# Attention scores computed two head groups at a time, with both groups held side by side in the score banks

A Trainium2 kernel in raw Bass, reviewed for correctness before it was run.

## The reference

~~~python
import numpy as np
import jax
import jax.numpy as jnp
def _softmax(x, axis=-1):
    return jax.nn.softmax(x, axis=axis)
def _gelu(x):
    return jax.nn.gelu(x, approximate=True)
def _silu(x):
    return jax.nn.silu(x)
def _sigmoid(x):
    return jax.nn.sigmoid(x)
def _layernorm(x, axis=-1, eps=1e-05):
    m = jnp.mean(x, axis=axis, keepdims=True)
    v = jnp.var(x, axis=axis, keepdims=True)
    return (x - m) / jnp.sqrt(v + eps)
def _scatter_add(tgt, idx, src, axis=0):
    return tgt.at[idx].add(src)
def _segment_sum(src, seg, n):
    return jax.ops.segment_sum(src, seg, n)
kernel_name = 'mk_xattn_ffn_d1_seqx_r8_f7d4ae'
def setup_inputs(seed: int=0):
    np.random.seed(seed)
    _w = jnp.asarray
    def _rec_inputs():
        import jax
        import jax.numpy as jnp
        _rk = jax.random.key(seed)
        x = -0.0002928 + 1 * jax.random.normal(jax.random.fold_in(_rk, 1), (64, 128, 128), jnp.float32)
        _lenS = 128 - jax.random.randint(jax.random.fold_in(_rk, 7), (64,), 0, max(1, 128 // 4) + 1, jnp.int32)
        _lenS2 = 120 - jax.random.randint(jax.random.fold_in(_rk, 8), (64,), 0, max(1, 120 // 4) + 1, jnp.int32)
        _ctx_1024P = jax.random.normal(jax.random.fold_in(_rk, 11), (64, 16, 128), jnp.float32)
        _ctx_1024c = jax.random.dirichlet(jax.random.fold_in(_rk, 511), 0.3 * jnp.ones((16,), jnp.float32), (64, 120))
        _ctx_1024t = jnp.einsum('bsk,bkd->bsd', _ctx_1024c, _ctx_1024P)
        _ctx_1024t = _ctx_1024t * jax.lax.rsqrt(jnp.mean(jnp.square(_ctx_1024t)) + 1e-12) * 0.953939
        ctx_1024 = -1.39393e-06 + 0.999914 * (_ctx_1024t + 0.3 * jax.random.normal(jax.random.fold_in(_rk, 611), (64, 120, 128), jnp.float32))
        fside_1x1xSxS2_0 = 0.000675642 + 1.00031 * jax.random.normal(jax.random.fold_in(_rk, 12), (1, 1, 128, 120), jnp.float32)
        return (x, ctx_1024, fside_1x1xSxS2_0)
    x, ctx_1024, fside_1x1xSxS2_0 = _rec_inputs()
    def _L0_xattn_setup():
        import jax, jax.numpy as jnp
        import numpy as np
        D_MODEL = 128
        N_HEAD = 16
        D_KEY = 64
        D_VALUE = 64
        def _split_heads(x, n_head, d_head):
            B, S, _ = x.shape
            return x.reshape(B, S, n_head, d_head).transpose(0, 2, 1, 3)
        key = jax.random.key(seed)
        ks = jax.random.split(key, 8)
        B, S = (2, 256)
        queries = jax.random.normal(ks[0], (B, S, D_MODEL), dtype=jnp.float32)
        keys = jax.random.normal(ks[1], (B, S, D_MODEL), dtype=jnp.float32)
        values = jax.random.normal(ks[2], (B, S, D_MODEL), dtype=jnp.float32)
        attn_bias = jax.random.normal(ks[3], (1, 1, S, S), dtype=jnp.float32)
        s = 1.0 / np.sqrt(D_MODEL)
        Wq = jax.random.normal(ks[4], (N_HEAD * D_KEY, D_MODEL), dtype=jnp.float32) * s
        Wk = jax.random.normal(ks[5], (N_HEAD * D_KEY, D_MODEL), dtype=jnp.float32) * s
        Wv = jax.random.normal(ks[6], (N_HEAD * D_VALUE, D_MODEL), dtype=jnp.float32) * s
        Wp = jax.random.normal(ks[7], (D_MODEL, N_HEAD * D_VALUE), dtype=jnp.float32) * s
        return {'queries': queries, 'keys': keys, 'values': values, 'attn_bias': attn_bias, 'Wq': Wq, 'Wk': Wk, 'Wv': Wv, 'Wp': Wp}
    _L0_xattn_all = _L0_xattn_setup()
    _L0_xattn_in = {k: v for k, v in _L0_xattn_all.items() if k in ('Wq', 'Wk', 'Wv', 'Wp')}
    del _L0_xattn_all
    def _L0_ffn_setup():
        import jax, jax.numpy as jnp
        import numpy as np
        CAPACITY = 2
        B, S, D, E, I = (4, 512, 128, 8, 512)
        key = jax.random.key(seed)
        k0, k1, k2, k3, k4 = jax.random.split(key, 5)
        x = jax.random.normal(k0, (B, S, D), dtype=jnp.float32)
        gate_w = jax.random.normal(k1, (E, D), dtype=jnp.float32) * 0.006
        w_gate = jax.random.normal(k2, (E, I, D), dtype=jnp.float32) * (1.0 / np.sqrt(D))
        w_up = jax.random.normal(k3, (E, I, D), dtype=jnp.float32) * (1.0 / np.sqrt(D))
        w_down = jax.random.normal(k4, (E, D, I), dtype=jnp.float32) * (1.0 / np.sqrt(I))
        return {'x': x, 'gate_w': gate_w, 'w_gate': w_gate, 'w_up': w_up, 'w_down': w_down}
    _L0_ffn_all = _L0_ffn_setup()
    _L0_ffn_in = {k: v for k, v in _L0_ffn_all.items() if k in ('gate_w', 'w_gate', 'w_up', 'w_down')}
    del _L0_ffn_all
    return {'x': x, 'ctx_1024': ctx_1024, 'fside_1x1xSxS2_0': fside_1x1xSxS2_0, 'L0_xattn_Wq': _L0_xattn_in['Wq'], 'L0_xattn_Wk': _L0_xattn_in['Wk'], 'L0_xattn_Wv': _L0_xattn_in['Wv'], 'L0_xattn_Wp': _L0_xattn_in['Wp'], 'L0_ffn_gate_w': _L0_ffn_in['gate_w'], 'L0_ffn_w_gate': _L0_ffn_in['w_gate'], 'L0_ffn_w_up': _L0_ffn_in['w_up'], 'L0_ffn_w_down': _L0_ffn_in['w_down']}
def reference(x, ctx_1024, fside_1x1xSxS2_0, L0_xattn_Wq, L0_xattn_Wk, L0_xattn_Wv, L0_xattn_Wp, L0_ffn_gate_w, L0_ffn_w_gate, L0_ffn_w_up, L0_ffn_w_down):
    import jax
    import jax.numpy as jnp
    def _L0_xattn_ref(queries, keys, values, attn_bias, Wq, Wk, Wv, Wp):
        import jax, jax.numpy as jnp
        import numpy as np
        D_MODEL = 128
        N_HEAD = 16
        D_KEY = 64
        D_VALUE = 64
        def _split_heads(x, n_head, d_head):
            B, S, _ = x.shape
            return x.reshape(B, S, n_head, d_head).transpose(0, 2, 1, 3)
        q = _split_heads(queries @ Wq.T, N_HEAD, D_KEY)
        k = _split_heads(keys @ Wk.T, N_HEAD, D_KEY)
        v = _split_heads(values @ Wv.T, N_HEAD, D_VALUE)
        scores = jnp.einsum('bhqd,bhkd->bhqk', q, k) * D_MODEL ** (-0.5) + attn_bias
        weights = jax.nn.softmax(scores, axis=-1)
        out = jnp.einsum('bhqk,bhkd->bhqd', weights, v)
        B, H, Sq, Dv = out.shape
        out = out.transpose(0, 2, 1, 3).reshape(B, Sq, H * Dv)
        return out @ Wp.T
    def _L0_ffn_ref(x, gate_w, w_gate, w_up, w_down):
        import jax, jax.numpy as jnp
        import numpy as np
        CAPACITY = 2
        B, S, D = x.shape
        E = gate_w.shape[0]
        k = S // E * CAPACITY
        logits = jnp.einsum('bsd,ed->bse', x, gate_w)
        affinity = jax.nn.softmax(logits, axis=-1)
        affinity = jnp.transpose(affinity, (0, 2, 1))
        gating, idx = jax.lax.top_k(affinity, k)
        bidx = jnp.arange(B)[:, None, None]
        x_in = x[bidx, idx]
        h = jax.nn.silu(jnp.einsum('bekd,eid->beki', x_in, w_gate)) * jnp.einsum('bekd,eid->beki', x_in, w_up)
        x_e = jnp.einsum('beki,edi->bekd', h, w_down)
        out = jnp.zeros_like(x).at[bidx, idx].add(gating[..., None] * x_e)
        return out
    x = x + _L0_xattn_ref(_layernorm(x, axis=-1), ctx_1024, ctx_1024, fside_1x1xSxS2_0, L0_xattn_Wq, L0_xattn_Wk, L0_xattn_Wv, L0_xattn_Wp)
    x = x + _L0_ffn_ref(_layernorm(x, axis=-1), L0_ffn_gate_w, L0_ffn_w_gate, L0_ffn_w_up, L0_ffn_w_down)
    return x
_drawn_inputs = setup_inputs
def setup_inputs(seed=0):
    import zlib
    import numpy as np
    out = dict(_drawn_inputs(seed))
    spreads = {}
    factors = {}
    for name, (base, spread) in spreads.items():
        noise = np.random.default_rng([zlib.crc32(name.encode()), seed]).standard_normal(out[name].shape)
        drawn = base * np.exp(spread * noise) if base else spread * noise
        out[name] = jnp.asarray(drawn.astype(out[name].dtype))
    for name, factor in factors.items():
        out[name] = (out[name] * factor).astype(out[name].dtype)
    return out
~~~

## The kernel before

This version passed the check below.

Parts that the change does not touch are left out, as marked.

~~~python
from contextlib import ExitStack
import concourse.bass as bass
from concourse import mybir
ALU = mybir.AluOpType
ACT = mybir.ActivationFunctionType
AX = mybir.AxisListType.X
F32 = mybir.dt.float32
F16 = mybir.dt.float16
U32 = mybir.dt.uint32
EPS = 1e-5
WSCALE = 16.0
FRONT = 5
DRAIN = 4
PV_LAG = 4
TURN_LAG = PV_LAG + 1
PROJ_LAG = PV_LAG + 2
def cross_attention_moe_kernel(nc, x, ctx_t, bias, wqkv_t, wp_t, gate_t, ffn_w, out):
    S, B, D = x.shape
    K = ctx_t.shape[2]
    HD = wqkv_t.shape[1] // 3
    PAIRS = wp_t.shape[1]
    H = 2 * PAIRS
    DH = HD // H
    GROUPS = 4
    GH = H // GROUPS
    GP = PAIRS // GROUPS
    E = gate_t.shape[1]
    I = ffn_w.shape[1] // (3 * E)
    CAP = S // E * 2
    WCH = ffn_w.shape[1] // B
    SCORE = float(D) ** -0.5 / (WSCALE * WSCALE)
    assert S == 128 and D == 128 and DH == 64 and B % 16 == 0 and CAP == 32
    QK = GP * (S + K)
    OW = DH + 1
    with ExitStack() as ctx:
        def sb(name, shape, dt):
            return ctx.enter_context(nc.sbuf_tensor(name, shape, dt))
        def sem(name):
            return ctx.enter_context(nc.semaphore(name))
# ... lines 40 to 53 left out
def attention(nc, v):
    x, ctx_t, bias, wqkv_t, wp_t, gate_t, ffn_w = (v[n] for n in (
        "x", "ctx_t", "bias", "wqkv_t", "wp_t", "gate_t", "ffn_w"))
    S, B, D, K, HD, H, DH, E = (v[n] for n in ("S", "B", "D", "K", "HD", "H", "DH", "E"))
    PAIRS, GROUPS, GH, GP, WCH, SCORE, QK, OW = (v[n] for n in (
        "PAIRS", "GROUPS", "GH", "GP", "WCH", "SCORE", "QK", "OW"))
    x_sb, xg_hi, xg_lo, ffn_hi, ffn_lo, logits, ident, ident_h, iota, gate_sb = (v[n] for n in (
        "x_sb", "xg_hi", "xg_lo", "ffn_hi", "ffn_lo", "logits", "ident", "ident_h", "iota", "gate_sb"))
    with ExitStack() as ctx:
        def sb(name, shape, dt):
            return ctx.enter_context(nc.sbuf_tensor(name, shape, dt))
        def two(name, shape, dt):
            return [sb(f"{name}{i}", shape, dt) for i in range(2)]
        def bank(name):
            return ctx.enter_context(nc.psum_tensor(name, [128, 512], F32))
        sem = v["sem"]
        w_hi = sb("w_hi", [D, 3 * HD], F16)
        w_lo = sb("w_lo", [D, 3 * HD], F16)
        wp_sb = sb("wp_sb", [2 * DH, PAIRS, D], F32)
        bias_sb = sb("bias_sb", [S, K], F32)
        half = sb("half", [128, 2], F32)
# ... lines 75 to 88 left out
        x2T = sb("x2T", [D, S], F32)
        qk = two("qk", [128, GROUPS, QK], F32)
        v_hi = two("v_hi", [128, H, OW], F16)
        v_lo = two("v_lo", [128, H, DH], F16)
        neg = two("neg", [S, GH, K], F32)
        negmax = two("negmax", [S, GH], F32)
        probs = two("probs", [S, GH, K], F32)
        p_parts = [sb(f"p_parts{i}", [S, 2, GH, 128], F16) for i in range(GROUPS)]
        pT = [sb(f"pT{i}", [128, 2 * GH, S], F16) for i in range(GROUPS)]
        rsum = sb("rsum", [S, GH], F32)
        o_sb = two("o_sb", [S, GH, DH], F32)
        oT = two("oT", [2 * DH, GP, S], F32)
        w_f = sb("w_f", [D, 3 * HD], F32)
        bk_s = [bank("bk_s0"), bank("bk_s1")]
        bk_a, bk_b, bk_o, bk_x, bk_y, bk_m = (bank(n) for n in ("bk_a", "bk_b", "bk_o", "bk_x", "bk_y", "bk_m"))
        xn_turned, x2_turned, gate_out = bk_m[:, 0:128].bitcast(F16), bk_m[:, 128:256], bk_m[:, 256:256 + E]
        loaded_wv, loaded_wq, loaded_wk = sem("loaded_wv"), sem("loaded_wq"), sem("loaded_wk")
        loaded_b, loaded_xc, loaded_ffn = sem("loaded_b"), sem("loaded_xc"), sem("loaded_ffn")
        weight_parts = ((loaded_wq, slice(0, HD)), (loaded_wk, slice(HD, 2 * HD)), (loaded_wv, slice(2 * HD, 3 * HD)))
        const_ready = sem("const_ready")
        ident_h_ready = sem("ident_h_ready")
# ... lines 110 to 118 left out
        xn_parts_ready, xT_ready, x2T_ready = sem("xn_parts_ready"), sem("xT_ready"), sem("x2T_ready")
        qk_written, qk_ready = sem("qk_written"), sem("qk_ready")
        v_written, v_hi_ready, v_lo_ready = sem("v_written"), sem("v_hi_ready"), sem("v_lo_ready")
        scores_written, neg_ready, probs_ready = sem("scores_written"), sem("neg_ready"), sem("probs_ready")
        p_hi_ready, p_lo_ready = sem("p_hi_ready"), sem("p_lo_ready")
        pT_moved = [sem(f"pT_moved{i}") for i in range(GROUPS)]
# ... lines 125 to 137 left out
        def alone(eng):
            eng.nop(nofuse=True)
        def slots(eng, slot, end=last, loop_end=loop_end, first=first):
            for t in range(first, FRONT):
# ... lines 142 to 193 left out
        def _(pool):
# ... lines 195 to 198 left out
            for i in range(2):
                pool.memset(v_hi[i][:, :, DH:OW], 1.0).then_inc(const_ready, 1)
            for i in range(GROUPS):
                pool.memset(p_parts[i][:, :, :, K:], 0.0).then_inc(const_ready, 1)
# ... lines 203 to 205 left out
            pool.iota(iota[:, :], pattern=[[1, 128]], base=0, channel_multiplier=0,
                      allow_small_or_imprecise_dtypes=True).then_inc(const_ready, 1)
            pool.wait_ge(const_ready, 11)
            pool.tensor_copy(ident_h[:, :], ident[:, :]).then_inc(ident_h_ready, 1)
# ... lines 210 to 217 left out
            def slot(t, par):
                c = chain(t)
                at = slice(t * WCH, (t + 1) * WCH) if isinstance(t, int) else bass.ds(t * WCH, WCH)
                i = (par + 1) % 2
                upper_parts(t - 1, GROUPS - 1)
# ... lines 223 to 235 left out
                    alone(pool)
                    pool.tensor_copy(ctx_hi[i][:, :], ctx_f[i][:, :]).then_inc(pool_chain, 1)
                if live(t):
                    if some(t):
                        pool.wait_ge(ffnw_ready, t)
                    pool.wait_ge(loaded_ffn, (t + 1) * 16)
                    alone(pool)
                    pool.tensor_scalar(wsc[:, :], wst[par][:, :], WSCALE, None, ALU.mult).then_inc(pool_chain, 1)
                upper_parts(t, 0)
                if live(t + 1):
                    pool.wait_ge(pool_chain, c[1])
                    pool.tensor_tensor(ctx_lo[i][:, :], ctx_f[i][:, :], ctx_hi[i][:, :],
                                       ALU.subtract).then_inc(ctx_ready, 1)
                    pool.wait_ge(xn_ready, t + 2)
                    if some(t + 1):
                        pool.wait_ge(xT_written, t + 1)
                    alone(pool)
                    pool.tensor_copy(xn_hi[:, :], xn[:, :]).then_inc(pool_chain, 1)
                    pool.wait_ge(pool_chain, c[3])
                    pool.tensor_tensor(xn_lo[:, :], xn[:, :], xn_hi[:, :], ALU.subtract).then_inc(xn_parts_ready, 1)
                upper_parts(t, 1)
                if live(t):
                    pool.wait_ge(pool_chain, c[2])
                    alone(pool)
                    pool.tensor_copy(ffn_hi[:, at], wsc[:, :]).then_inc(pool_chain, 1)
                if live(t - 4):
                    pool.wait_ge(xn2_ready, t - 3)
                    alone(pool)
                    pool.tensor_copy(xg_hi[:, t - 4, :], xn2[:, :]).then_inc(pool_chain, 1)
                upper_parts(t, 2)
                if live(t):
                    pool.wait_ge(pool_chain, c[4])
                    pool.tensor_tensor(ffn_lo[:, at], wsc[:, :], ffn_hi[:, at], ALU.subtract).then_inc(ffnw_ready, 1)
                if live(t - 4):
                    pool.wait_ge(pool_chain, c[5])
                    pool.tensor_tensor(xg_lo[:, t - 4, :], xn2[:, :], xg_hi[:, t - 4, :],
                                       ALU.subtract).then_inc(xg_ready, 1)
            def chain(t):
                def before(lag, each):
                    return each * (t - lag) if not isinstance(t, int) else each * min(max(t - lag, 0), B)
                c = 1 + (t + 1) + before(-1, 2) + before(0, 2) + before(4, 1)
                out = [c + 1]
                for batch in (t + 1, t, t + 1, t, t - 4):
                    out.append(out[-1] + (1 if live(batch) else 0))
                return out
            slots(pool, slot)
        @block.scalar
        def _(act):
            for loaded_part, at in weight_parts:
                act.dma_start(w_f[:, at], wqkv_t[:, at]).then_inc(loaded_part, 16)
            act.dma_start(bias_sb[:, :], bias).then_inc(loaded_b, 16)
            act.dma_start(wp_sb[:, :, :], wp_t).then_inc(loaded_b, 16)
            act.dma_start(gate_sb[:, :], gate_t).then_inc(loaded_b, 16)
            for loaded_part, at in weight_parts:
                act.wait_ge(loaded_part, 16)
                nc.scalar.activation(w_hi[:, at], w_f[:, at], ACT.Copy, scale=WSCALE).then_inc(w_hi_ready, 1)
            def step(t, par, g):
                n = 4 * (t - 1) + g
                tw, gw, pw = (t, g - 1, par) if g else (t - 1, GROUPS - 1, (par + 1) % 2)
                b4, g4 = behind(t, g, PROJ_LAG)
                if live(b4):
                    act.wait_ge(oT_written, 4 * b4 + g4 + 1)
                    if some(4 * b4 + g4 - 1):
                        act.wait_ge(proj_written, 4 * b4 + g4 - 1)
                    nc.scalar.copy(oT[g4 % 2][:, :, :].rearrange("p a b -> p (a b)"),
                                   bk_x[:, 0:GP * S]).then_inc(oT_ready, 1)
                if live(tw):
                    act.wait_ge(qk_written, 4 * tw + gw + 1)
                    if some(4 * (tw - 2) + gw + 1):
                        act.wait_ge(scores_written, 4 * (tw - 2) + gw + 1)
                    nc.scalar.copy(qk[pw][:, gw, :], bk_a[:, 0:QK]).then_inc(qk_ready, 1)
                    act.wait_ge(v_written, 4 * tw + gw + 1)
                    if some(4 * (tw - 2) + gw + 1):
                        act.wait_ge(pv_written, 4 * (tw - 2) + gw + 1)
                    nc.scalar.copy(v_hi[pw][0:K, GH * gw:GH * (gw + 1), 0:DH],
                                   bk_b[0:K, 0:GH * DH].rearrange("p (a b) -> p a b", a=GH)).then_inc(v_hi_ready, 1)
                if gw == 2:
                    if live(tw - 4):
                        act.wait_ge(x2T_written, tw - 3)
                    if live(tw + 1):
                        act.wait_ge(xT_written, tw + 2)
                        if some(4 * tw):
                            act.wait_ge(qk_written, 4 * tw)
                        nc.scalar.copy(xT[(pw + 1) % 2][:, :, :].rearrange("p a b -> p (a b)"),
                                       xn_turned).then_inc(xT_ready, 1)
                    if live(tw - 4):
                        if some(tw - 4):
                            act.wait_ge(logits_written, tw - 4)
                        nc.scalar.copy(x2T[:, :], x2_turned).then_inc(x2T_ready, 1)
                if gw == GROUPS - 1 and live(tw - 4):
                    act.wait_ge(logits_written, tw - 3)
                    nc.scalar.copy(logits[:, tw - 4, :], gate_out).then_inc(logits_ready, 1)
                if live(t - 1):
                    act.wait_ge(neg_ready, n + 1)
                    if some(n - 1):
                        act.wait_ge(p_lo_ready, n - 1)
                    for i in range(GH):
                        e = nc.scalar.activation(probs[g % 2][:, i, :], neg[g % 2][:, i, :], ACT.Exp,
                                                 bias=negmax[g % 2][:, i:i + 1], scale=-1.0)
                    e.then_inc(probs_ready, 1)
            slots(act, lambda t, par: [step(t, par, g) for g in range(GROUPS)])
            step(last, last % 2, 0)
        @block.vector
        def _(dve):
            dve.wait_ge(const_ready, 11)
            def step(t, par, g):
                n = 4 * (t - 1) + g
                tw, gw, pw = (t, g - 1, par) if g else (t - 1, GROUPS - 1, (par + 1) % 2)
                if live(t - 1):
                    dve.wait_ge(scores_written, n + 1)
                    if some(n - 1):
                        dve.wait_ge(probs_ready, n - 1)
                    alone(dve)
                    for i in range(GH):
                        r = nc.vector.tensor_tensor_reduce(
                            out=neg[g % 2][:, i, :], in0=bk_s[i % 2][:, (i // 2) * K:(i // 2 + 1) * K],
                            in1=bias_sb[:, :], scale=-SCORE, scalar=3.0e38, op0=ALU.add, op1=ALU.min,
                            accum_out=negmax[g % 2][:, i:i + 1])
                    r.then_inc(neg_ready, 1)
                if live(tw):
                    dve.wait_ge(v_hi_ready, 4 * tw + gw + 1)
                    at = slice(GH * gw, GH * (gw + 1))
                    nc.vector.tensor_tensor(v_lo[pw][0:K, at, :], bk_b[0:K, 0:GH * DH].rearrange("p (a b) -> p a b", a=GH),
                                            v_hi[pw][0:K, at, 0:DH], ALU.subtract).then_inc(v_lo_ready, 1)
                b2, g2 = behind(t, g, PV_LAG)
                if live(b2):
                    dve.wait_ge(pv_written, 4 * b2 + g2 + 1)
                    if some(4 * b2 + g2):
                        dve.wait_ge(o_ready, 4 * b2 + g2)
                    o = bk_o[:, 0:GH * OW].rearrange("p (a b) -> p a b", a=GH)
                    nc.vector.reciprocal(rsum[:, :], o[:, :, DH]).then_inc(rsum_ready, 1)
                if g == (PROJ_LAG + 3) % GROUPS and live(t - 3):
                    dve.wait_ge(proj_written, 4 * (t - 3) + 4)
                    nc.vector.tensor_tensor(x_sb[:, t - 3, :], x_sb[:, t - 3, :], bk_y[:, 0:D],
                                            ALU.add).then_inc(x1_ready, 1)
                if g == 0 and live(t + 1):
                    dve.wait_ge(loaded_xc, (t + 2) * 32)
                    if some(t + 1):
                        dve.wait_ge(stats_ready, t + 1)
                    alone(dve)
                    nc.vector.bn_stats(stats[:, 0, :], x_sb[:, t + 1, :]).then_inc(x_stats_ready, 1)
                if live(b2):
                    dve.wait_ge(rsum_ready, 4 * b2 + g2 + 1)
                    if some(4 * b2 + g2 - 1):
                        dve.wait_ge(oT_written, 4 * b2 + g2 - 1)
                    nc.vector.scalar_tensor_tensor(
                        out=o_sb[g2 % 2][:, :, :], in0=o[:, :, 0:DH], scalar=1.0 / WSCALE,
                        in1=rsum[:, :].rearrange("p (a b) -> p a b", b=1).to_broadcast([S, GH, DH]),
                        op0=ALU.mult, op1=ALU.mult).then_inc(o_ready, 1)
                if g == (PROJ_LAG + 3) % GROUPS and live(t - 3):
                    dve.wait_ge(x1_ready, t - 2)
                    alone(dve)
                    nc.vector.bn_stats(stats[:, 1, :], x_sb[:, t - 3, :]).then_inc(x1_stats_ready, 1)
                if g == 1 and live(t + 1):
                    dve.wait_ge(rstd_ready, t + 2)
                    if some(t + 1):
                        dve.wait_ge(xn_parts_ready, t + 1)
                    nc.vector.tensor_scalar(xn[:, :], x_sb[:, t + 1, :], mv[:, 0, 0:1], rstd[:, 0:1],
                                            ALU.subtract, ALU.mult).then_inc(xn_ready, 1)
                if g == 0:
                    if live(t + 1):
                        dve.wait_ge(x_stats_ready, t + 2)
                    if live(t - 4):
                        dve.wait_ge(x1_stats_ready, t - 3)
                        if some(t - 4):
                            dve.wait_ge(xn2_ready, t - 4)
                    if some(t + 1):
                        dve.wait_ge(rstd_ready, t + 1)
                    alone(dve)
                    for k in [k for k, b in ((0, t + 1), (1, t - 4)) if live(b)]:
                        a = nc.vector.bn_aggr(mv[:, k, :], stats[:, k, :])
                    a.then_inc(stats_ready, 1)
                b1, g1 = behind(t, g, 1)
                if live(b1):
                    dve.wait_ge(p_hi_ready, 4 * b1 + g1 + 1)
                    nc.vector.tensor_tensor(p_parts[g1][:, 1, :, 0:K], probs[g1 % 2][:, :, :],
                                            p_parts[g1][:, 0, :, 0:K], ALU.subtract).then_inc(p_lo_ready, 1)
                if g == 1 and live(t - 4):
                    dve.wait_ge(rstd_ready, t + 2)
                    if some(t - 4):
                        dve.wait_ge(x2T_written, t - 4)
                    if some(t - 4):
                        dve.wait_ge(xg_ready, t - 4)
                    nc.vector.tensor_scalar(xn2[:, :], x_sb[:, t - 4, :], mv[:, 1, 0:1], rstd[:, 1:2],
                                            ALU.subtract, ALU.mult).then_inc(xn2_ready, 1)
            def slot(t, par):
                for g in range(GROUPS):
                    step(t, par, g)
            slot(first, first % 2)
            for i in range(3):
                at = weight_parts[i][1]
                dve.wait_ge(w_hi_ready, i + 1)
                nc.vector.scalar_tensor_tensor(out=w_lo[:, at], in0=w_f[:, at], scalar=WSCALE, in1=w_hi[:, at],
                                               op0=ALU.mult, op1=ALU.subtract).then_inc(w_ready, 1)
            dve.wait_ge(loaded_b, 48)
            nc.vector.tensor_scalar(bias_sb[:, :], bias_sb[:, :], 1.0 / SCORE, None,
                                    ALU.mult).then_inc(bias_ready, 1)
            dve.wait_ge(bias_ready, 1)
            slots(dve, slot, first=first + 1)
        @block.tensor
        def _(pe):
            pe.wait_ge(const_ready, 11)
            pe.wait_ge(ident_h_ready, 1)
            def product(out, lhs, rhs, **kw):
                (lh, ll), (rh, rl) = lhs, rhs
                nc.tensor.matmul(out, lh, rh, start=True, stop=False)
                nc.tensor.matmul(out, ll, rh, start=False, stop=False)
                return nc.tensor.matmul(out, lh, rl, start=False, stop=True)
            def step(t, par, g):
                n = 4 * (t - 1) + g
                if live(t - 1):
                    p1 = (par + 1) % 2
                    pe.wait_ge(qk_ready, n + 1)
                    if some(n):
                        pe.wait_ge(neg_ready, n)
                    for j in range(GP):
                        for h in range(2):
                            r = slice(DH * h, DH * (h + 1))
                            m = nc.tensor.matmul(bk_s[h][:, j * K:(j + 1) * K], qk[p1][r, g, j * S:(j + 1) * S],
                                                 qk[p1][r, g, GP * S + j * K:GP * S + (j + 1) * K],
                                                 start=True, stop=True)
                    m.then_inc(scores_written, 1)
                b2, g2 = behind(t, g, PV_LAG)
                if live(b2):
                    p2 = par
                    pe.wait_ge(pT_moved[g2], 16 * (b2 + 1))
                    pe.wait_ge(v_lo_ready, 4 * b2 + g2 + 1)
                    if some(4 * b2 + g2):
                        pe.wait_ge(o_ready, 4 * b2 + g2)
                    for i in range(GH):
                        h = GH * g2 + i
                        ph, pl = pT[g2][0:K, i, :], pT[g2][0:K, GH + i, :]
                        nc.tensor.matmul(bk_o[:, i * OW:(i + 1) * OW], ph, v_hi[p2][0:K, h, :], start=True, stop=False)
                        nc.tensor.matmul(bk_o[:, i * OW:i * OW + DH], ph, v_lo[p2][0:K, h, :], start=False, stop=False)
                        m = nc.tensor.matmul(bk_o[:, i * OW:(i + 1) * OW], pl, v_hi[p2][0:K, h, :], start=False, stop=True)
                    m.then_inc(pv_written, 1)
                b3, g3 = behind(t, g, TURN_LAG)
                if live(b3):
                    pe.wait_ge(o_ready, 4 * b3 + g3 + 1)
                    if some(4 * b3 + g3):
                        pe.wait_ge(oT_ready, 4 * b3 + g3)
                    for j in range(GP):
                        m = nc.tensor.transpose(bk_x[:, j * S:(j + 1) * S],
                                                o_sb[g3 % 2][:, 2 * j:2 * j + 2, :].rearrange("p a b -> p (a b)"),
                                                ident[:, :])
                    m.then_inc(oT_written, 1)
                b4, g4 = behind(t, g, PROJ_LAG)
                if live(b4):
                    if isinstance(b4, int) and b4 + g4 == 0:
                        pe.wait_ge(loaded_b, 48)
                    pe.wait_ge(oT_ready, 4 * b4 + g4 + 1)
                    if g4 == 0:
                        if some(b4):
                            pe.wait_ge(x1_ready, b4)
                    for j in range(GP):
                        m = nc.tensor.matmul(bk_y[:, 0:D], oT[g4 % 2][:, j, :], wp_sb[:, GP * g4 + j, :],
                                             start=(g4 == 0 and j == 0), stop=(g4 == GROUPS - 1 and j == GP - 1))
                    m.then_inc(proj_written, 1)
                cT = ctx_hi[par][:, :], ctx_lo[par][:, :]
                if live(t):
                    if g == 0:
                        if isinstance(t, int) and t == 0:
                            pe.wait_ge(w_ready, 2)
                        pe.wait_ge(xT_ready, t + 1)
                        pe.wait_ge(ctx_ready, t + 1)
                    if some(4 * t + g):
                        pe.wait_ge(qk_ready, 4 * t + g)
                    xp = xT[par][:, 0, :], xT[par][:, 1, :]
                    for j in range(GP):
                        for base, at, wide, r in ((0, j * S, S, xp), (HD, GP * S + j * K, K, cT)):
                            c = base + 2 * DH * (GP * g + j)
                            w = w_hi[:, c:c + 2 * DH], w_lo[:, c:c + 2 * DH]
                            m = product(bk_a[:, at:at + wide], w, r)
                    m.then_inc(qk_written, 1)
                if g == 2:
                    if some(upto(t - 4)):
                        pe.wait_ge(logits_ready, upto(t - 4))
                    if live(t) and some(t + 1):
                        pe.wait_ge(xT_ready, t + 1)
                    if live(t - 4):
                        if some(t - 4):
                            pe.wait_ge(x2T_ready, t - 4)
                        pe.wait_ge(xn2_ready, t - 3)
                        nc.tensor.transpose(x2_turned, xn2[:, :], ident[:, :]).then_inc(x2T_written, 1)
                    if live(t + 1):
                        pe.wait_ge(xn_parts_ready, t + 2)
                        nc.tensor.transpose(xn_turned[:, 0:S], xn_hi[:, :], ident_h[:, :])
                        nc.tensor.transpose(xn_turned[:, S:2 * S], xn_lo[:, :], ident_h[:, :]).then_inc(xT_written, 1)
                if g == GROUPS - 1 and live(t - 4):
                    pe.wait_ge(x2T_ready, t - 3)
                    if live(t + 1):
                        pe.wait_ge(xT_ready, t + 2)
                    nc.tensor.matmul(gate_out, x2T[:, :], gate_sb[:, :],
                                     start=True, stop=True).then_inc(logits_written, 1)
                if live(t):
                    if isinstance(t, int) and t == 0 and g == 0:
                        pe.wait_ge(w_ready, 3)
                    if some(4 * t + g):
                        pe.wait_ge(v_lo_ready, 4 * t + g)
                    c = 2 * HD + GH * DH * g
                    product(bk_b[0:K, 0:GH * DH], cT, (w_hi[:, c:c + GH * DH], w_lo[:, c:c + GH * DH])
                            ).then_inc(v_written, 1)
            slots(pe, lambda t, par: [step(t, par, g) for g in range(GROUPS)])
def routing(nc, v, scratch, bk_aff, bk_idx):
    S, B, E, CAP = (v[n] for n in ("S", "B", "E", "CAP"))
    logits, ident, pick, gain, sem = (v[n] for n in ("logits", "ident", "pick", "gain", "sem"))
    R = B // 16
    used = [0]
    def part(*shape):
        size = 1
        for n in shape:
            size *= n
        used[0] += size
        names = "abcd"[:len(shape)]
        dims = dict(zip(names, shape))
        flat = scratch[:, used[0] - size:used[0]]
        if len(shape) == 1:
            return flat
        return flat.rearrange(f"p ({' '.join(names)}) -> p {' '.join(names)}", **dims)
    top, total, share = part(B), part(B), part(B)
    shifted, weights = part(B, E), part(B, E)
    aff = part(R, 4, 4, E)
    affT = part(R, S)
    vals, idx_f, idx_g, vals_T = (part(R, CAP) for _ in range(4))
    idx = part(R, CAP).bitcast(U32)
    regroup = part(4, 4, 4, E // 4)
    exp_ready, aff_ready, aff_written, chain = (sem(n) for n in (
        "exp_ready", "aff_ready", "aff_written", "routing_chain"))
    shifted_ready, regroup_ready = sem("shifted_ready"), sem("regroup_ready")
    idx_ready, idx_written = sem("idx_ready"), sem("idx_written")
    count = [0]
    flat = lambda a: a.rearrange("p a b -> p (a b)")
    def done(dve, instruction):
        count[0] += 1
        instruction.then_inc(chain, 1)
        dve.wait_ge(chain, count[0])
    def take(dve, k, first, end):
        at, back = slice(8 * k, 8 * (k + 1)), end - first - 1
        for r in range(first, end):
            if k:
# ... lines 576 to 587 left out
    def regrouped(pe, call, first, end):
        pe.wait_ge(idx_ready, call)
        nc.tensor.matmul(bk_idx[:, CAP * first:CAP * end], regroup.rearrange("p a b c d -> p (a b c d)"),
                         flat(idx_f[:, first:end, :]), start=True, stop=True).then_inc(idx_written, 1)
    def tokens(dve, call, first, end):
        quads = slice(4 * first, 4 * end)
        dve.wait_ge(chain, count[0])
        nc.vector.tensor_copy(idx_f[:, first:end, :], idx[:, first:end, :]).then_inc(idx_ready, 1)
# ... lines 596 to 602 left out
    with nc.Block() as block:
# ... lines 604 to 608 left out
        def _(pool):
# ... lines 610 to 613 left out
            g.then_inc(regroup_ready, 1)
        @block.tensor
        def _(pe):
            pe.wait_ge(aff_ready, 1)
            for r in range(R):
                m = nc.tensor.transpose(bk_aff[:, S * r:S * (r + 1)], aff[:, r, :, :, :].rearrange("p a b c -> p (a b c)"),
                                        ident[:, :])
            m.then_inc(aff_written, 1)
# ... lines 622 to 624 left out
        def _(dve):
# ... lines 626 to 632 left out
            for r in range(R):
                at = slice(16 * r, 16 * (r + 1))
                a = nc.vector.tensor_tensor(
                    aff[:, r, :, :, :].rearrange("p q j e -> p j q e"),
# ... lines 637 to 645 left out
def experts(nc, v):
    S, B, D, E, I, CAP = (v[n] for n in ("S", "B", "D", "E", "I", "CAP"))
    x_sb, xg_hi, xg_lo, ffn_hi, ffn_lo, ident_h, iota, pick, gain, out, sem = (v[n] for n in (
        "x_sb", "xg_hi", "xg_lo", "ffn_hi", "ffn_lo", "ident_h", "iota", "pick", "gain", "out", "sem"))
    R = B // 16
    M = 4
    T = M * 4 * CAP
    IC = I // 128
    UP, DOWN = E * I, 2 * E * I
    with ExitStack() as ctx:
        def sb(name, shape, dt):
            return ctx.enter_context(nc.sbuf_tensor(name, shape, dt))
        def two(name, shape, dt):
            return [sb(f"{name}{i}", shape, dt) for i in range(2)]
        def bank(name, dt=F32):
            return ctx.enter_context(nc.psum_tensor(name, [128, 2048 // mybir.dt.size(dt)], dt))
# ... lines 662 to 690 left out
        def rounds(eng, step):
# ... lines 692 to 698 left out
            if R > 2:
                with eng.Fori(1, R - 1, 1) as r:
                    one(r, True, True)
            if R > 1:
                one(R - 1, False, True)
        def quad_of(e, odd):
            if isinstance(e, int):
# ... lines 706 to 710 left out
        def _(sp):
            def move(r, e):
                sp.wait_ge(y_lo_ready, E * r + e + 1)
                sp.nop(nofuse=True)
                if e == 0:
                    if some(M * r):
                        sp.wait_ge(scatter_written, M * r)
                to = slice(CAP * (e % 4), CAP * (e % 4 + 1))
                for q in range(4):
                    sp.dma_start(y_all[to, e // 4, q, :, :, :], y[CAP * q:CAP * (q + 1), :, :, :]).then_inc(y_moved, 16)
            def store(r, m):
                sp.wait_ge(out_ready, M * r + m + 1)
                sp.nop(nofuse=True)
                b = 16 * r + 4 * m
                at = bass.ds(b, 4) if not isinstance(b, int) else slice(b, b + 4)
                sp.dma_start(out[:, at, :], x_sb[:, at, :]).then_inc(stored, 16)
            def one(r, stores):
# ... lines 728 to 732 left out
            with sp.Fori(1, R, 1) as r:
                one(r, True)
            for m in range(M):
                store(R - 1, m)
            sp.wait_ge(stored, 16 * R * M)
        @block.tensor
        def _(pe):
            def turn(r1, m):
# ... lines 741 to 744 left out
                for i in range(E):
                    t = nc.tensor.transpose(bk_h[:, i * 128:(i + 1) * 128], hot_t[:, i, :], ident_h[:, :])
                t.then_inc(hot_written, 1)
            def gather(r1, m, q, ahead=False):
# ... lines 749 to 754 left out
                G = E // 4
                rhs = (hot_ahead[m % 2] if ahead else hot)[:, G * q:G * (q + 1), :].rearrange("p a b -> p (a b)")
                b = 16 * r1 + 4 * m + q
                nc.tensor.matmul(bk[:, 0:E * CAP], xg_hi[:, b, :], rhs, start=True, stop=True)
                nc.tensor.matmul(bk[:, E * CAP:2 * E * CAP], xg_lo[:, b, :], rhs,
                                 start=True, stop=True).then_inc(gather_written, 1)
            def projections(r, e, n, ic):
                k = IC * n + ic
# ... lines 763 to 765 left out
                for bk, written, free, base in ((bk_g, gate_written, silu_ready, 0), (bk_u, up_written, hid_f_ready, UP)):
# ... lines 767 to 772 left out
                    hi, lo = x_in[:, par, 0, e, :], x_in[:, par, 1, e, :]
                    nc.tensor.matmul(o, ffn_hi[:, at], hi, start=True, stop=False)
                    nc.tensor.matmul(o, ffn_lo[:, at], hi, start=False, stop=False)
                    nc.tensor.matmul(o, ffn_hi[:, at], lo, start=False, stop=True).then_inc(written, 1)
            def down(n, e, par):
                pe.wait_ge(hid_lo_ready, IC * (n + 1))
                if some(n):
                    pe.wait_ge(y_f_ready, n)
                for m in range(M):
                    for ic in range(IC):
                        at = bass.ds(DOWN + e * I + ic * D, D)
                        o = bk_y[:, m * D:(m + 1) * D]
                        hh, hl = (hid[i][par][:, ic, m * 128:(m + 1) * 128] for i in range(2))
                        nc.tensor.matmul(o, hh, ffn_hi[:, at], start=ic == 0, stop=False)
                        nc.tensor.matmul(o, hl, ffn_hi[:, at], start=False, stop=False)
                        t = nc.tensor.matmul(o, hh, ffn_lo[:, at], start=False, stop=ic == IC - 1)
                t.then_inc(down_written, 1)
            def scatter(r, m, bk, groups=range(E // 4)):
                G = E // 4
# ... lines 792 to 798 left out
                for q in range(4):
                    first, last = whole or q == 0, whole or q == 3
                    for g in groups:
                        for i in range(2):
                            t = nc.tensor.matmul(bk[:, q * D:(q + 1) * D], back[:, m, G * q + g, :],
                                                 y_all[:, g, q, i, m, :], start=first and g + i == 0,
                                                 stop=last and g == G - 1 and i == 1)
# ... lines 806 to 839 left out
            for m in range(M):
                for q in range(4):
                    gather(0, m, q, True)
                    if q == 1 and m < M - 1:
                        turn(0, m + 1)
# ... lines 845 to 854 left out
        def _(act):
# ... lines 856 to 905 left out
            for m in range(M):
                for q in range(4):
                    x_in_part(0, m, q, True)
            rounds(act, step)
            hid_hi(E * R - 1, IC - 1, 1)
# ... lines 911 to 935 left out
        def _(dve):
# ... lines 937 to 1004 left out
            for m in range(M):
                hot_columns(0, m, True)
                if m < M - 1:
                    hot_rows(0, m + 1)
# ... lines 1009 to 1016 left out
def kernel(x, ctx_1024, fside_1x1xSxS2_0, L0_xattn_Wq, L0_xattn_Wk, L0_xattn_Wv, L0_xattn_Wp,
# ... lines 1018 to 1041 left out
    args = [nc.dram_tensor(name, a.shape, mybir.dt.from_np(a.dtype), kind="ExternalInput").ap()
            for name, a in arrays.items()]
    out = nc.dram_tensor("out", arrays["x"].shape, F32, kind="ExternalOutput").ap()
# ... lines 1045 to 1048 left out
~~~

## The change

The tensor engine now issues the score matmuls for two consecutive head groups in one burst on even steps, instead of one group on every step. The pair sits side by side in each of the two score banks, using 4·K = 480 of 512 fp32 columns. `scores_written` still rises once per group, so the vector engine can begin the bias-and-minimum pass on the first group while the second is being produced. The tensor engine then waits on the score consumers half as often.

~~~diff
--- before.py
+++ after.py
@@ -347,9 +347,9 @@
                         dve.wait_ge(probs_ready, n - 1)
                     alone(dve)
                     for i in range(GH):
                         r = nc.vector.tensor_tensor_reduce(
-                            out=neg[g % 2][:, i, :], in0=bk_s[i % 2][:, (i // 2) * K:(i // 2 + 1) * K],
+                            out=neg[g % 2][:, i, :], in0=bk_s[i % 2][:, (g % 2 * GP + i // 2) * K:(g % 2 * GP + i // 2 + 1) * K],
                             in1=bias_sb[:, :], scale=-SCORE, scalar=3.0e38, op0=ALU.add, op1=ALU.min,
                             accum_out=negmax[g % 2][:, i:i + 1])
                     r.then_inc(neg_ready, 1)
                 if live(tw):
@@ -442,20 +442,22 @@
                 nc.tensor.matmul(out, ll, rh, start=False, stop=False)
                 return nc.tensor.matmul(out, lh, rl, start=False, stop=True)
             def step(t, par, g):
                 n = 4 * (t - 1) + g
-                if live(t - 1):
+                if live(t - 1) and g % 2 == 0:
                     p1 = (par + 1) % 2
-                    pe.wait_ge(qk_ready, n + 1)
+                    pe.wait_ge(qk_ready, n + 2)
                     if some(n):
                         pe.wait_ge(neg_ready, n)
-                    for j in range(GP):
-                        for h in range(2):
-                            r = slice(DH * h, DH * (h + 1))
-                            m = nc.tensor.matmul(bk_s[h][:, j * K:(j + 1) * K], qk[p1][r, g, j * S:(j + 1) * S],
-                                                 qk[p1][r, g, GP * S + j * K:GP * S + (j + 1) * K],
-                                                 start=True, stop=True)
-                    m.then_inc(scores_written, 1)
+                    for gs in (g, g + 1):
+                        for j in range(GP):
+                            at = (gs - g) * GP + j
+                            for h in range(2):
+                                r = slice(DH * h, DH * (h + 1))
+                                m = nc.tensor.matmul(bk_s[h][:, at * K:(at + 1) * K], qk[p1][r, gs, j * S:(j + 1) * S],
+                                                     qk[p1][r, gs, GP * S + j * K:GP * S + (j + 1) * K],
+                                                     start=True, stop=True)
+                        m.then_inc(scores_written, 1)
                 b2, g2 = behind(t, g, PV_LAG)
                 if live(b2):
                     p2 = par
                     pe.wait_ge(pT_moved[g2], 16 * (b2 + 1))
~~~

## The check

The check is the build for the chip, then a run in the instruction-level simulator with its race detector on. The run must end, and the outputs must be finite and agree with the reference within bounds. The ways it can end:

A. it passes
B. a data race: two accesses to the same memory (SBUF, PSUM or DRAM) that nothing orders, a PSUM bank conflict among them
C. a semaphore race: a wait that different increments can meet, or an increment or clear that is not ordered with a wait and can change what the wait sees
D. deadlock or hang: instructions wait on each other for ever, whether the build finds the cycle, the simulator stops, or the run times out
E. NaN or inf turns up in an output or on the way
F. wrong values: finite, but they differ from the reference by more than the check allows
G. a read of memory that was never written or still holds another tile's data, or an access out of bounds
H. the build refuses the kernel: no space, an operand or instruction that the hardware rules do not allow, or a check of the builder such as low-precision accumulation
I. the chip stops the program with an error

## The review, before the run

**Shapes and layout.** GROUPS = 4, H = 16, GH = 4, GP = 2, K = 120. On the PE side `at = (gs - g) * GP + j` runs over 0..3, so columns end at 480, inside the 512 of a bank. DVE reads `(g % 2 * GP + i // 2) * K` in `bk_s[i % 2]`. Even groups land at 0 and 1, odd groups at 2 and 3, with h = i % 2, so writer and reader agree. Every score matmul is a complete group with `start=True, stop=True`. Clearing the bank's written bits leaves earlier data in place, as it already did for j = 0 and 1. Values are unchanged.

**qk operands.** At even g, PE reads `qk[p1][r, gs, ...]` for gs = g and g + 1 after `pe.wait_ge(qk_ready, n + 2)`. With n = 4(t-1)+g, that count covers group g + 1. Overwriting is guarded in ACT by `scores_written` at 4(tw-2)+gw+1, which still rises once per group after that group's reads. Safe.

**Deadlock.** The tightest new wait is at PE (t, 2), which needs `qk_ready` ≥ 4t. ACT makes that copy at its step (t, 0). It needs `qk_written` 4t from PE (t-1, 3), and an oT turn also issued at (t-1, 3). Its place in ACT comes before that step's Exp wait. At PE (t, 0) the wait is 4(t-1)+2, met by ACT step (t-1, 2). ACT's Exp in step (t-1, 1) needs `neg_ready` for group 4(t-2)+1, whose scores PE issued at (t-1, 0). No cycle appears. Odd steps wait for no scores, and B batches of four groups divide evenly into pairs.

**Counts.** `scores_written` gets two increments per even step and none on odd steps, so four per batch as before. All come from PE matmuls in program order. DVE waits for n + 1 and ACT's threshold is unchanged, so no semaphore race is visible.

**Reuse across pairs.** PE waits for `neg_ready` ≥ n before a pair. All groups below n have then been read, so old columns are not overwritten early.

**Inside a pair.** This place deserves the least trust. `m.then_inc(scores_written, 1)` sits inside `for gs in (g, g + 1)`. After the first four matmuls the semaphore reaches n + 1. DVE's `dve.wait_ge(scores_written, n + 1)` is then met, and it reads columns 0..239 of `bk_s[0]` and `bk_s[1]`. PE has no wait between gs = g and gs = g + 1, and carries on writing columns 240..479 of the same two banks on the same 128 partitions. The `neg_ready` wait comes only before the next pair.

Take t = 1, g = 0. DVE is released at count 1 while the four matmuls for count 2 may still be running. DVE's four reads alternate between the two banks, as do PE's four writes. Nothing orders PE's second half against DVE's first-group read in either direction.

The bytes are disjoint, but a bank is the unit of conflict. The Trainium skill's page "PSUM — Partial Sum Buffer" says a TensorE write and a VectorE access to one bank and quadrant collide even at disjoint columns, and that the hardware does not arbitrate. The old code had no such overlap: one increment followed all writes, and the next writes waited for `neg_ready`.

The rest of the file respects the bank rule. For `bk_m`, which holds three disjoint regions, PE waits on `xT_ready`, `x2T_ready` and `logits_ready` before each write. ACT waits for `x2T_written` before copying `xn_turned`. The score banks now lack that protection. One increment of 2 after the pair, or a DVE wait for the end of the pair, would restore it.

**Other items.** No new allocation or dtype appears, and no unwritten data is read.

Chances: A 11%, B 80%, C 2%, D 3%, E 0.5%, F 1%, G 1%, H 1%, I 0.5%.

Forecast: B

## The result

The version failed with a data race.

~~~text
PsumBankConflict: PSUM bank conflict (core 0): DVE READ(bk_s0) and the earlier PE WRITE(bk_s0) both use PSUM bank 0, partitions 0-31, and nothing orders them: the earlier instruction is PE instruction #71 and engine DVE is only synchronized with PE instructions through #68. Two engines may not access one 2048-byte PSUM bank within the same 32-partition quadrant at the same time, reads included and whether or not their bytes overlap (here partitions 0-127 on PE and 0-127 on DVE): the bank is one single-ported RAM per partition and the hardware does not arbitrate. On trn2 the NEFF runs to completion and NRT reports TRAINIUM_NC_ERROR_TYPE_PSUM_COLLISION (NRT_EXEC_COMPLETED_WITH_ERR, code 1004), a colliding read can return corrupted data and a colliding Activation or DVE write is mostly dropped; measured for every pairing of a PE write, an Activation read or write and a DVE read or write in one block, clean across quadrants and across banks. Order the two with a semaphore wait, or put them on different banks. (neuron-cc's scheduler fences such pairs, in a pass concourse does not run; Tile serializes the accesses to each PSUM bank.)
Prior Instruction I-2540 :  PE Matmult out=[dt.float32@bk_s0_set+360:[[512, 128], [1, 120]]] in=[dt.float32@qk0_set+872:[[1984, 64], [1, 120]], dt.float32@qk0_set+624:[[1984, 64], [1, 128]]] start_tensor_calc=True stop_tensor_calc=True tile_size=(64, 128) tile_position=(0, 0) 
Current Instruction I-1649 : DVE TENSOR_TENSOR_REDUCE_ADD_MIN out=[dt.float32@neg0_set:[[480, 128], [1, 120]], dt.float32@negmax0_set:[[4, 128], [1, 1]]] in=[dt.float32@bk_s0_set:[[512, 128], [1, 120]], dt.float32@bias_sb_set:[[120, 128], [1, 120]], 300000000000000000000000000000000000000, -0.00034526698300124393] isa_opcode=174 verify=True op_name=TENSOR_TENSOR_REDUCE_ADD_MIN rd1_en=True subdim=0 shape=CustomDveShape.TTSS imm2=0.0 row=1 perf_max=0 stateful=False 
~~~

## The repair

A later version passed the same check. Against the failing version:

~~~diff
--- before.py
+++ after.py
@@ -336,19 +336,19 @@
             slots(act, lambda t, par: [step(t, par, g) for g in range(GROUPS)])
             step(last, last % 2, 0)
         @block.vector
         def _(dve):
             dve.wait_ge(const_ready, 11)
             def step(t, par, g):
                 n = 4 * (t - 1) + g
                 tw, gw, pw = (t, g - 1, par) if g else (t - 1, GROUPS - 1, (par + 1) % 2)
                 if live(t - 1):
-                    dve.wait_ge(scores_written, n + 1)
+                    dve.wait_ge(scores_written, n + 2 - g % 2)
                     if some(n - 1):
                         dve.wait_ge(probs_ready, n - 1)
                     alone(dve)
                     for i in range(GH):
                         r = nc.vector.tensor_tensor_reduce(
                             out=neg[g % 2][:, i, :], in0=bk_s[i % 2][:, (g % 2 * GP + i // 2) * K:(g % 2 * GP + i // 2 + 1) * K],
                             in1=bias_sb[:, :], scale=-SCORE, scalar=3.0e38, op0=ALU.add, op1=ALU.min,
                             accum_out=negmax[g % 2][:, i:i + 1])
                     r.then_inc(neg_ready, 1)
~~~

## Why

**The fault.** The change puts two head groups side by side in the same two score banks, and it raises the semaphore after the first of them:

- On PE, `m.then_inc(scores_written, 1)` stands inside `for gs in (g, g + 1):`. No wait separates the two halves.
- On DVE, `dve.wait_ge(scores_written, n + 1)` at an even step is met by the increment of the first half.

From there, PE writes columns 240 to 479 of `bk_s[0]` and `bk_s[1]` while DVE may read columns 0 to 239 of the same banks, on the same 128 partitions. The wait `pe.wait_ge(neg_ready, n)` stands only in front of a pair. It orders the pair after older reads, and does nothing inside the pair. The bytes are disjoint, but the bank is shared.

**How the message follows.** QK is 2·(128 + 120) = 496 and a row of `qk` is 4·496 = 1984.

- The PE write goes to `bk_s0_set+360`, so `at` = 3 and h = 0. Its operands start at 624 = 496 + 128 and 872 = 496 + 256 + 120, so gs = 1 and j = 1. It is the third of the four matmuls in the second half of a pair that began at g = 0.
- The DVE instruction reads `bk_s0` from column 0 into `neg0` and `negmax0`, which is i = 0 of an even step.
- The matmul that carries the first half's increment is the fourth of that half. Three instructions later is exactly the third matmul of the second half, which fits "PE instruction #71" against "synchronized with PE instructions through #68".

The trip also fits t = 1. The operand `qk0` makes t odd. The printed code issues 4·15 matmuls in slot 0, and two transposes at g = 2 of slots -1 and 0, which is 64 before the pair. The fourth score matmul is then the 68th. This count assumes that the numbering starts at 1 and takes only matmuls and transposes, and that the helpers left out switch the later stages off until then.

**The repair.** One line changes, to `dve.wait_ge(scores_written, n + 2 - g % 2)`. At even g it asks for n + 2, and at odd g for n + 1. Since n is one larger at the odd step, both are the same number: the count after the whole pair. DVE therefore reads neither group until all eight matmuls are done.

The other direction was already held: the next pair waits for `neg_ready` to cover every earlier group. With both edges present the two engines are not in a score bank at the same time, so this is a cure and not a silenced check. It adds no cycle, since PE waits for nothing between the halves. The largest even n is 4B - 2, so the largest wait is 4B, which PE reaches.

The column arithmetic on both sides, `pe.wait_ge(qk_ready, n + 2)` and the increment per group are the same in the failing and the passing version. They are not faults in themselves. The increment per group is harmless once no bank reader acts on the middle value; ACT's waits on it guard `qk`, which is in SBUF.

**Not settled.** The price is that DVE can no longer start on the first group while PE produces the second. No run above gives a time for either version. Whether the failing version's values would have been right is also not shown, because the checker stopped it.

## On a chip

Yes, if the accesses overlap in time, and the first half's increment invites that. The Trainium skill's page on PSUM states that a TensorE write and a VectorE read in one bank and quadrant collide even at disjoint columns: the run ends with status 1004 and the colliding read mostly returns wrong data. How often these two streams would meet on a chip was not run.

## The review in hindsight

The forecast was right, and so was the place. The deciding step was to ask what lies between the increment and PE's next write: "PE has no wait between gs = g and gs = g + 1, and carries on writing columns 240..479 of the same two banks". The review then judged the pair by bank instead of by byte, and compared it with `bk_m`, where the same file waits for the bank's readers before each burst of writes.

The case it worked out, t = 1 and g = 0, agrees with the operands in the message. Of the two remedies it offered, a DVE wait for the end of the pair is the one the passing version uses; the single increment of 2 was not run. No real flaw in the argument shows.

## What to carry to other kernels

When a change packs more work into one PSUM bank, check order by bank and 32-partition quadrant; disjoint columns are no protection. A semaphore raised part way through a burst of writes releases any reader that waits for that count while the rest of the burst may still be writing the bank. Check whether every reader waits for the count at the end of the burst, or whether the parts meant to overlap lie on different banks. Check both directions: reader after last write, and next write after last reader.
